# A change to a kernel

A Trainium2 kernel in raw Bass for eight cores. Each change is traced through the code before it is run; then its result is given, and at the end why.

## The inputs

From the reference program:

~~~python
kernel_name = 'mk_prb_d1_jaxref_2048_062567'
def setup_inputs(seed: int = 0):
    np.random.seed(seed)
    _w = jnp.asarray
    def _L0_attn_setup():
        import jax, jax.numpy as jnp
        import numpy as np
        N_HEAD = 16
        RMS_EPS = 1.1920929e-07
        def _rotate_half(u):
            u1 = u[..., ::2]
            u2 = u[..., 1::2]
            return jnp.stack((-u2, u1), axis=-1).reshape(u.shape)
        def _rope_sin_cos(T, D):
            inv_freq = 1.0 / 10000.0 ** (jnp.arange(0, D, 2, dtype=jnp.float32) / D)
            t = jnp.arange(T, dtype=jnp.float32)
            freqs = t[:, None] * inv_freq[None, :]
            sin = jnp.repeat(jnp.sin(freqs), 2, axis=-1)
            cos = jnp.repeat(jnp.cos(freqs), 2, axis=-1)
            return (sin[None, None], cos[None, None])
        def _rms_norm(u):
            return u * jax.lax.rsqrt(jnp.mean(u * u, axis=-1, keepdims=True) + RMS_EPS)
        key = jax.random.key(seed)
        k1, k2, k3 = jax.random.split(key, 3)
        B, T, C = (2, 2048, 2048)
        x = jax.random.normal(k1, (B, T, C), dtype=jnp.float32)
        W_qkv = jax.random.normal(k2, (3 * C, C), dtype=jnp.float32) * 0.02
        W_o = jax.random.normal(k3, (C, C), dtype=jnp.float32) * 0.02
        return {'x': x, 'W_qkv': W_qkv, 'W_o': W_o}
    _L0_attn_in = _L0_attn_setup()
    def _L0_ffn_setup():
        import jax, jax.numpy as jnp
        import numpy as np
        NUM_EXPERTS = 32
        TOP_K = 4
        HIDDEN = 2048
        INTER = 768
        key = jax.random.key(seed)
        k1, k2, k3, k4 = jax.random.split(key, 4)
        hidden_states = jax.random.normal(k1, (4, 512, HIDDEN), dtype=jnp.float32)
        gate = jax.random.normal(k2, (HIDDEN, NUM_EXPERTS), dtype=jnp.float32) * 0.02
        gate_up_proj = jax.random.normal(k3, (NUM_EXPERTS, HIDDEN, 2 * INTER), dtype=jnp.float32) * 0.02
        down_proj = jax.random.normal(k4, (NUM_EXPERTS, INTER, HIDDEN), dtype=jnp.float32) * 0.02
        return {'hidden_states': hidden_states, 'gate': gate, 'gate_up_proj': gate_up_proj, 'down_proj': down_proj}
    _L0_ffn_in = _L0_ffn_setup()
    _d = {
        "L0_attn_x": _L0_attn_in["x"],
        "L0_attn_W_qkv": _L0_attn_in["W_qkv"],
        "L0_attn_W_o": _L0_attn_in["W_o"],
        "L0_ffn_gate": _L0_ffn_in["gate"],
        "L0_ffn_gate_up_proj": _L0_ffn_in["gate_up_proj"],
        "L0_ffn_down_proj": _L0_ffn_in["down_proj"],
    }
    _x0 = _d["L0_attn_x"]
    _d["L0_attn_x"] = jax.random.normal(jax.random.fold_in(jax.random.key(seed), 1), (4, 2048, 2048), dtype=_x0.dtype)
    del _x0
    return _d
~~~

## The kernel

This version passes the check below. Parts that the changes do not touch are left out, as marked.

~~~python
import numpy as np
import ml_dtypes
import concourse.bass as bass
import concourse.mybir as mybir
from concourse.bass_utils import run_bass_kernel_spmd
F32 = mybir.dt.float32
BF16 = mybir.dt.bfloat16
U32 = mybir.dt.uint32
I32 = mybir.dt.int32
AF = mybir.ActivationFunctionType
ALU = mybir.AluOpType
AX = mybir.AxisListType
P = 128
D = 2048
H = 16
HD = 128
TOWN = 1024
TSEQ = 2048
NE = 32
FI = 768
KD = D // P
KF = FI // P
NT = TOWN // P
NTS = TSEQ // P
NB = 2 * NE
NPC = 6
# ... lines 27 to 32 stand in the diff
SB_BASE = 16512
SB_TOP = 229344
def attention_steps():
    out = []
    for p in range(H // 2):
# ... lines 38 to 72 stand in the diff
ENTS = [en for g in range(2) for en in ENTS if en[0] == g]
NEN = len(ENTS)
GEND = [max(t for t in range(NEN) if ENTS[t][0] == g) for g in range(2)]
MASKED = [en[3] for en in ENTS]
NMASK = sum(MASKED)
def bank_uses():
    m, a, f = {}, {}, {}
    nm, na, nf = 0, [0, 0, 0, 0], [0, 0, 0, 0]
    for i in range(NTS):
        for half in range(2):
            m["LN", i, half] = (nm % 4, nm // 4)
            nm += 1
    for kind, u, v in SCHED:
        keys = {"TX": [("TX", u, 0), ("TX", u, 1)], "GU": [("GU", u, v)], "HT": [("HT", u, 0)],
                "DN": [("DN", u, 2 * v), ("DN", u, 2 * v + 1)]}.get(kind, [])
        for key in keys:
            m[key] = (nm % 4, nm // 4)
            nm += 1
        fixed = []
        if kind == "V":
            fixed = [(("V", u, v), v % 2)]
# ... lines 94 to 102 stand in the diff
            a[key] = (b, na[b])
            na[b] += 1
            if key[0] not in ("AV", "DE"):
                nf[b] += 1
                f[key] = nf[b]
    return m, a, f
MU, AU, AF_COUNT = bank_uses()
GU_ORDER = [(u, v) for kind, u, v in SCHED if kind == "GU"]
def build_nc():
    nc = bass.Bass("TRN2", target_bir_lowering=False)
    x_d = nc.dram_tensor("x_tiles", [NTS, P, D], F32, kind="ExternalInput")
# ... lines 114 to 119 left out
    rope_d = nc.dram_tensor("rope", [2, P, TSEQ], BF16, kind="ExternalInput")
    mask_d = nc.dram_tensor("maskm", [2, P, P], BF16, kind="ExternalInput")
    constb_d = nc.dram_tensor("constb", [4, P, P], BF16, kind="ExternalInput")
    fconst_d = nc.dram_tensor("fconst", [P, 8], F32, kind="ExternalInput")
    ao_d = nc.dram_tensor("ao_scr", [H, P, TOWN], BF16)
    xn_d = nc.dram_tensor("xn_scr", [TOWN, D], BF16)
    tab_d = nc.dram_tensor("tab_scr", [P * NB, 4], U32)
    y4_d = [nc.dram_tensor(f"y4_scr{i}", [4 * TOWN, D // 2], F32) for i in range(2)]
    out_d = nc.dram_tensor("out", [NT, P, D], F32, kind="ExternalOutput")
    def at(name, shape, dtype, off):
        esz = {BF16: 2, F32: 4, U32: 4, I32: 4}[dtype]
        nbytes = int(np.prod(shape[1:])) * esz
        assert SB_BASE + off + nbytes <= SB_TOP, (name, off, nbytes)
        return nc.alloc_sbuf_tensor_at(name, shape, dtype, offset=SB_BASE + off)
    xnT = at("xnT", [P, KD * TSEQ], BF16, 0)
# ... lines 135 to 141 stand in the diff
    vbuf = at("vbuf", [P, NTS * 256], BF16, AT)
    kf = at("kf", [P, TSEQ], BF16, AT + 8192)
    qf = at("qf", [P, TOWN], BF16, AT + 12288)
    q_sb = [at(f"q_sb{i}", [P, 512], BF16, AT + 14336 + i * 1024) for i in range(2)]
    qa = [at(f"qa{i}", [P, 512], F32, AT + 16384 + i * 2048) for i in range(2)]
    attnT = [at(f"attnT{i}", [P, 512], BF16, AT + 16384 + i * 1024) for i in range(4)]
    qb = at("qb", [P, 512], F32, AT + 20480)
    rbln = at("rbln", [P, 512], F32, AT + 22528)
    rstd = at("rstd", [P, 512], BF16, AT + 24576)
    rope = at("rope_sb", [P, 2 * TSEQ], BF16, AT + 25600)
    attn_out = at("attn_out", [P, H * TOWN], BF16, AT)
    C0 = AT + 33792
    atst = [at(f"atst{i}", [P, 512], BF16, C0 + i * 1024) for i in range(2)]
    M0 = C0 + 2048
    xT = [at(f"xT{i}", [P, D], BF16, M0 + i * 4096) for i in range(2)]
    yb = [at(f"yb{i}", [P, D // 2], F32, M0 + 8192 + i * 4096) for i in range(2)]
    xg = at("xg", [P, D], BF16, M0 + 16384)
    hb = [at(f"hb{i}", [P, FI], BF16, M0 + 20480 + i * 1536) for i in range(2)]
# ... lines 160 to 170 stand in the diff
    onesb2d = at("onesb2d", [P, P], BF16, C1 + 512)
    trib = at("trib", [P, P], BF16, C1 + 768)
    maskm = at("maskm_sb", [P, 2 * P], BF16, C1 + 1024)
# ... lines 174 to 180 stand in the diff
    gateb = at("gateb", [P, KD * 32], BF16, C1 + 4352)
    RT = AT + 8192
    r_w = at("r_w", [P, 256], F32, RT)
    r_eq = at("r_eq", [P, 256], F32, RT + 1024)
# ... lines 185 to 205 left out
    ES = ExitStack()
    PM = [ES.enter_context(nc.psum_tensor(f"PM{i}", [P, 512], F32)) for i in range(4)]
    PA = [ES.enter_context(nc.psum_tensor(f"PA{i}", [P, 512], F32)) for i in range(4)]
    PMb = [t[:].bitcast(BF16) for t in PM]
    sem = lambda n: ES.enter_context(nc.semaphore(n))
    m_full = [sem(f"m_full{i}") for i in range(4)]
    m_free = [sem(f"m_free{i}") for i in range(4)]
    a_full = [sem(f"a_full{i}") for i in range(4)]
# ... lines 214 to 222 stand in the diff
    rt_pe = sem("rt_pe")
    rt_sub = sem("rt_sub")
    rt_ex = sem("rt_ex")
    rt_m = sem("rt_m")
# ... lines 227 to 245 left out
    r_in = [sem(f"r_in{i}") for i in range(NR)]
    rx_in = [sem(f"rx_in{i}") for i in range(NR)]
# ... lines 248 to 250 left out
    y_sc = [sem("y_sc0"), sem("y_sc1")]
    y4_in = [sem(f"y4_in{i}") for i in range(4)]
    cmb_dve = sem("cmb_dve")
    out_st = sem("out_st")
    def xcols(k, c0, n):
        return xnT[:, k * TSEQ + c0: k * TSEQ + c0 + n]
    def x_half(half, i):
        return xnT[:].rearrange("p (k t) -> p k t", t=TSEQ)[:, 8 * half:8 * half + 8, i * P:(i + 1) * P]
    def half_in(bank):
        return PMb[bank].rearrange("p (k t) -> p k t", t=P)
# ... lines 261 to 270 left out
    def m_read(engine, *key):
        bank, n = MU[key]
        engine.wait_ge(m_free[bank], n + 1)
    def a_filled(engine, *key):
        engine.wait_ge(a_full[AU[key][0]], AF_COUNT[key])
    def a_read(engine, *key):
        bank, n = AU[key]
        engine.wait_ge(a_free[bank], n + 1)
    def pe_ln(tensor, i):
        tensor.wait_ge(ln_out, i + 1)
        for half in range(2):
            bank, n = MU["LN", i, half]
            if n:
                tensor.wait_ge(m_free[bank], n)
# ... lines 285 to 288 left out
            tr.then_inc(m_full[bank], 1)
    def pe_x_ready(tensor, i):
        for half in range(2):
            m_read(tensor, "LN", i, half)
    def pe_logits(tensor):
        tensor.wait_ge(gate_in, 16)
        for tb in range(NT):
# ... lines 296 to 306 left out
    def pe_v(tensor, p, tt):
        bank, n = AU["V", p, tt]
# ... lines 309 to 312 left out
        if n:
            tensor.wait_ge(a_free[bank], n)
# ... lines 315 to 321 left out
    def pe_perm(tensor, h, t):
        tensor.wait_ge(qk_ev, 6 * h + t + 1)
        tensor.matmul(out=PA[AU["Q", h, t][0]][:], lhsT=permb[:], rhs=q_sb[t % 2][:],
                      start=True, stop=True).then_inc(perm_pe, 1)
    def pe_ssq(tensor, h, t):
        bank, n = AU["SS", h, t]
        if n:
            tensor.wait_ge(a_free[bank], n)
        tensor.wait_ge(sq_act, 6 * h + t + 1)
# ... lines 331 to 337 stand in the diff
            tensor.wait_ge(w_in[w % NW], w_count(w))
        bank, n = AU["Q", h, t]
        if n:
            tensor.wait_ge(a_free[bank], n)
        tg = t if t < 2 else t - 2
        for k in range(KD):
# ... lines 344 to 351 stand in the diff
        if masked:
            tensor.wait_ge(mk_dve, mask_count(h, t))
        else:
            bank, n = AU["SC", h, t]
            tensor.wait_ge(a_free[bank], n + 1)
        (ab, an), (db, dn) = AU["AV", h, g], AU["DE", h, g]
        if first:
            if an:
                tensor.wait_ge(a_free[ab], an)
            if dn:
                tensor.wait_ge(a_free[db], dn)
        tensor.matmul(out=PA[ab][:, c0:512], lhsT=vbuf[:, kt * 256 + (h % 2) * P: kt * 256 + (h % 2 + 1) * P],
                      rhs=attnT[t % 4][:, c0:512], start=first, stop=last, skip_group_check=True)
        tensor.matmul(out=PA[db][:, c0:512], lhsT=onesb2d[:], rhs=attnT[t % 4][:, c0:512],
                      start=first, stop=last, skip_group_check=True).then_inc(av_pe, 1)
# ... lines 367 to 381 stand in the diff
        bank, n = AU["W", og, tb]
        tensor.wait_ge(a_free[bank], n)
        for c in range(H):
            w = w_piece("W", og, c // 4)
            if tb == 0 and c % 4 == 0:
                tensor.wait_ge(w_in[w % NW], w_count(w))
            mm = tensor.matmul(out=PA[bank][:], lhsT=attn_out[:, c * TOWN + tb * P: c * TOWN + (tb + 1) * P],
# ... lines 389 to 391 left out
    def pe_tx(tensor, b):
        tensor.wait_ge(xg_in, 16 * (b + 1))
        for half in range(2):
            bank, n = MU["TX", b, half]
            tensor.wait_ge(m_free[bank], n)
# ... lines 397 to 400 left out
            tr.then_inc(m_full[bank], 1)
    def pe_piece_in(tensor, b, i):
        n = NPC * (b // 2) + i
        if b % 2:
            tensor.wait_ge(rx_in[n % NR], 16 * (n // NR + 1))
        else:
            tensor.wait_ge(r_in[n % NR], 16 * (n // NR + 1))
        return ring[n % NR]
    def pe_gu(tensor, b, i):
        buf = pe_piece_in(tensor, b, i)
        if i == 0:
            m_read(tensor, "TX", b, 0)
            m_read(tensor, "TX", b, 1)
        bank, n = MU["GU", b, i]
        tensor.wait_ge(m_free[bank], n)
# ... lines 416 to 418 left out
        mm.then_inc(m_full[bank], 1)
    def pe_ht(tensor, b):
        for i in range(4):
            m_read(tensor, "GU", b, i)
        bank, n = MU["HT", b, 0]
        tensor.wait_ge(m_free[bank], n)
        for j in range(KF):
            tr = tensor.transpose(out=PMb[bank][:, j * P:(j + 1) * P], in_=hb[b % 2][:, j * P:(j + 1) * P],
                                  identity=identb[:])
        tr.then_inc(m_full[bank], 1)
    def pe_dn(tensor, b, i):
        buf = pe_piece_in(tensor, b, 4 + i)
        if i == 0:
            m_read(tensor, "HT", b, 0)
        for c in range(2):
            bank, n = MU["DN", b, 2 * i + c]
            tensor.wait_ge(m_free[bank], n)
            for j in range(KF):
                mm = tensor.matmul(out=PM[bank][:], lhsT=hT[:, j * P:(j + 1) * P],
                                   rhs=buf[:, j * 1024 + c * 512: j * 1024 + (c + 1) * 512],
# ... lines 439 to 452 stand in the diff
        for kind, u, v in SCHED:
            if kind == "V":
                pe_v(tensor, u, v)
# ... lines 456 to 469 stand in the diff
                pe_tx(tensor, u)
            elif kind == "GU":
                pe_gu(tensor, u, v)
            elif kind == "HT":
# ... lines 474 to 476 left out
    def act_square(scalar, h, t):
        scalar.wait_ge(sum_dve, 6 * h + t + 1)
        scalar.activation(out=q_sb[t % 2][:], in_=qa[t % 2][:], func=AF.Square).then_inc(sq_act, 1)
    def act_rstd(scalar, h, t):
        bank, n = AU["SS", h, t]
        a_filled(scalar, "SS", h, t)
        scalar.activation(out=rbln[:], in_=PA[bank][:], func=AF.Ln,
                          bias=fconst[:, 1:2], scale=1.0 / HD).then_inc(a_free[bank], 1)
        if 6 * h + t >= 1:
            scalar.wait_ge(qk_out, 6 * h + t)
        if t == 0 and h >= 1:
            a_read(scalar, "AV", h - 1, 1)
        scalar.drain()
# ... lines 490 to 506 stand in the diff
            if t >= 4:
                scalar.wait_ge(av_pe, NEN * h + t - 3)
            scalar.activation(out=attnT[t % 4][:, c0:512], in_=PA[bank][:, c0:512],
                              func=AF.Exp).then_inc(a_free[bank], 1)
    def act_sf(scalar, h, g):
        bank, n = AU["DE", h, g]
        scalar.wait_ge(av_pe, NEN * h + GEND[g] + 1)
        scalar.drain()
        scalar.activation(out=rbln[:], in_=PA[bank][:], func=AF.Ln).then_inc(a_free[bank], 1)
        if g == 1:
            a_read(scalar, "AV", h, 0)
        scalar.drain()
        scalar.activation(out=rstd[:], in_=rbln[:], func=AF.Exp, scale=-1.0).then_inc(den_rb, 1)
    def act_gu(scalar, b, i, q):
# ... lines 521 to 524 left out
        scalar.activation(out=s[:], in_=gs[q % 2][:], func=AF.Exp, scale=-1.0)
        scalar.drain()
        scalar.activation(out=s[:], in_=s[:], func=AF.Ln, bias=fconst[:, 4:5])
        scalar.drain()
        scalar.activation(out=s[:], in_=s[:], func=AF.Exp, scale=-1.0).then_inc(silu_act, 1)
    def act_dn(scalar, b, i):
        bank, n = MU["DN", b, 2 * i]
        scalar.wait_ge(m_full[bank], n + 1)
        if b >= 1:
            scalar.wait_ge(y_sc[i], 16 * b)
# ... lines 535 to 567 stand in the diff
        for kind, u, v in SCHED:
            if kind == "V":
                bank, n = AU["V", u, v]
                a_filled(scalar, "V", u, v)
                scalar.copy(out=vbuf[:, v * 512:(v + 1) * 512], in_=PA[bank][:]).then_inc(a_free[bank], 1)
            elif kind == "Q":
                if (u, v) == (0, 0):
# ... lines 575 to 587 stand in the diff
                scalar.copy(out=xT[u % 2][:, 8 * P:16 * P], in_=PMb[bank]).then_inc(m_free[bank], 1)
            elif kind == "GU":
                act_gu(scalar, u, v, q)
                q += 1
            elif kind == "DN":
# ... lines 593 to 599 left out
    def route_top4(vector):
# ... lines 601 to 631 left out
        for tb in range(NT):
            vector.drain()
            add = vector.tensor_tensor(out=r_mc[:, (tb + 1) * 32:(tb + 2) * 32], in0=r_mc[:, tb * 32:(tb + 1) * 32],
                                       in1=r_m[:, tb * 32:(tb + 1) * 32], op=ALU.add)
        add.then_inc(rt_m, 1)
# ... lines 637 to 643 left out
    def route_places(vector):
# ... lines 645 to 658 left out
        for n in range(5):
            st = 1 << n
# ... lines 661 to 720 left out
        vector.tensor_scalar(out=r_f[1][:], in0=r_f[1][:], scalar1=2.0, scalar2=1.0, op0=ALU.mult, op1=ALU.add)
        vector.scalar_tensor_tensor(out=r_f[2][:], in0=r_e4[:], scalar=2.0, in1=r_f[2][:], op0=ALU.mult, op1=ALU.add)
# ... lines 723 to 725 left out
        vector.tensor_tensor(out=r_f[1][:], in0=r_f[1][:], in1=r_f[3][:], op=ALU.mult)
        vector.tensor_scalar(out=r_i[3][:], in0=r_i[1][:], scalar1=127, scalar2=None, op0=ALU.bitwise_and)
        vector.drain()
        vector.tensor_tensor(out=r_f[2][:], in0=r_f[1][:], in1=r_f[2][:], op=ALU.add)
        vector.tensor_copy(out=r_f[0][:], in_=r_i[3][:])
        vector.drain()
        vector.scalar_tensor_tensor(out=rowi[:], in0=r_f[0][:], scalar=float(NB), in1=r_f[2][:],
# ... lines 733 to 761 stand in the diff
        vector.drain()
        vector.tensor_tensor(out=qa[t % 2][:], in0=q_sb[t % 2][:], in1=rope[:, tg * 512:(tg + 1) * 512],
                             op=ALU.mult)
    def dve_rot(vector, h, t):
        tg = t if t < 2 else t - 2
        bank, n = AU["Q", h, t]
        vector.wait_ge(perm_pe, 6 * h + t + 1)
        vector.tensor_tensor(out=qb[:], in0=PA[bank][:], in1=rope[:, TSEQ + tg * 512:TSEQ + (tg + 1) * 512],
                             op=ALU.mult).then_inc(a_free[bank], 1)
        vector.drain()
        vector.tensor_add(out=qa[t % 2][:], in0=qa[t % 2][:], in1=qb[:]).then_inc(sum_dve, 1)
    def dve_norm(vector, h, t):
        dst, c0 = (qf, t * 512) if t < 2 else (kf, (t - 2) * 512)
        vector.wait_ge(ss_rstd, 6 * h + t + 1)
        vector.drain()
# ... lines 777 to 789 stand in the diff
                bank, n = AU["SC", h, t]
                vector.wait_ge(a_free[bank], n + 1)
                vector.tensor_mul(out=attnT[t % 4][:, c0:c0 + P], in0=attnT[t % 4][:, c0:c0 + P],
                                  in1=maskm[:, half * P:(half + 1) * P]).then_inc(mk_dve, 1)
    def dve_sf(vector, h, g):
        bank, n = AU["AV", h, g]
# ... lines 796 to 798 left out
        vector.tensor_tensor(out=atst[g][:], in0=PA[bank][:], in1=rstd[:],
                             op=ALU.mult).then_inc(a_free[bank], 1)
    def dve_gate(vector, b, i, q):
        bank, n = MU["GU", b, i]
        vector.wait_ge(m_full[bank], n + 1)
        vector.tensor_scalar(out=gs[q % 2][:], in0=PM[bank][:, 0:192], scalar1=-80.0, scalar2=None,
                             op0=ALU.max).then_inc(gs_dve, 1)
    def dve_hidden(vector, b, i, q):
        bank, n = MU["GU", b, i]
        vector.wait_ge(silu_act, q + 1)
        vector.drain()
        vector.tensor_tensor(out=gs[q % 2][:], in0=gs[q % 2][:], in1=sl[q % 2][:], op=ALU.mult)
        vector.drain()
        vector.tensor_tensor(out=hb[b % 2][:, i * 192:(i + 1) * 192], in0=gs[q % 2][:],
                             in1=PM[bank][:, 192:384], op=ALU.mult).then_inc(m_free[bank], 1)
    def dve_dn(vector, b, i):
        bank, n = MU["DN", b, 2 * i + 1]
        vector.wait_ge(m_full[bank], n + 1)
        if b >= 1:
            vector.wait_ge(y_sc[i], 16 * b)
# ... lines 819 to 831 stand in the diff
        for kind, u, v in SCHED:
# ... lines 833 to 858 stand in the diff
                vector.tensor_copy(out=xT[u % 2][:, 0:8 * P], in_=PMb[bank]).then_inc(m_free[bank], 1)
            elif kind == "GU":
                dve_gate(vector, u, v, q)
                q += 1
                late = (kind, u, v)
            elif kind == "HT":
                bank, n = MU["HT", u, 0]
                vector.wait_ge(m_full[bank], n + 1)
# ... lines 867 to 883 stand in the diff
        if e == NE - 1 and i >= 4:
            gpsimd.indirect_dma_start(
                out=ring[n % NR][:], out_offset=None, in_=wall_d[:],
                in_offset=bass.IndirectOffsetOnAxis(ap=widx[:, i * 33 + NE:i * 33 + NE + 1], axis=0),
                bounds_check=bound[NE * NPC * P], oob_is_err=False).then_inc(r_in[n % NR], 16)
        else:
            gpsimd.dma_start(out=ring[n % NR][:],
                             in_=wall_d[n * P:(n + 1) * P, :]).then_inc(r_in[n % NR], 16)
    def load_other(gpsimd, n):
        e, i = n // NPC, n % NPC
        gpsimd.indirect_dma_start(
            out=ring[n % NR][:], out_offset=None, in_=wall_d[:],
            in_offset=bass.IndirectOffsetOnAxis(ap=widx[:, i * 33 + e:i * 33 + e + 1], axis=0),
            bounds_check=bound[NE * NPC * P], oob_is_err=False).then_inc(rx_in[n % NR], 16)
    def load_w(gpsimd, w):
        gpsimd.dma_start(out=wring[w % NW][:], in_=watt_d[w]).then_inc(w_in[w % NW], 16)
# ... lines 900 to 904 left out
    def scatter_y(gpsimd, b, i):
        m_read(gpsimd, "DN", b, 2 * i)
        m_read(gpsimd, "DN", b, 2 * i + 1)
        gpsimd.indirect_dma_start(
            out=y4_d[i][:], out_offset=bass.IndirectOffsetOnAxis(ap=tabS[:, 4 * b + 1:4 * b + 2], axis=0),
            in_=yb[i][:], in_offset=None,
            bounds_check=bound[4 * TOWN], oob_is_err=False).then_inc(y_sc[i], 16)
    def w_ended(kind, u, v):
        if kind == "V" and v == NTS // 2 - 1:
# ... lines 914 to 916 left out
        if kind == "W" and v == NT - 1:
            return [w_piece("W", u, i) for i in range(4)]
        return []
    def run_gpsimd(gpsimd):
        for rows in (TOWN, 4 * TOWN, P * NB, NE * NPC * P):
# ... lines 922 to 932 stand in the diff
            gpsimd.indirect_dma_start(
# ... lines 934 to 943 stand in the diff
        gpsimd.wait_ge(xs_st[1], 16 * (NT // 2))
        for half in range(2):
            bank, n = MU["LN", NTS - 2, half]
            gpsimd.wait_ge(m_full[bank], n + 1)
        gather_x(gpsimd, 0)
        late = None
        for kind, u, v in SCHED:
            if late is not None and kind not in ("TX", "HT"):
                scatter_y(gpsimd, late[0], late[1])
                late = None
            if kind in ("V", "Q", "W"):
# ... lines 955 to 960 left out
            elif kind == "TX":
                bank, n = MU["TX", u, 1]
                if u + 1 < NB:
                    gpsimd.wait_ge(m_full[bank], n + 1)
                    gather_x(gpsimd, u + 1)
            elif kind in ("GU", "DN"):
                piece = NPC * (u // 2) + (v if kind == "GU" else 4 + v)
                bank, n = MU[("GU", u, v) if kind == "GU" else ("DN", u, 2 * v + 1)]
                gpsimd.wait_ge(m_full[bank], n + 1)
                if u % 2 == 0:
                    load_other(gpsimd, piece)
                elif piece + NR < NE * NPC:
                    load_piece(gpsimd, piece + NR)
                if kind == "DN":
# ... lines 975 to 992 stand in the diff
            for g in range(2):
                a_read(sync, "AV", h, g)
                sync.dma_start(out=ao_d[h][:, g * 512:(g + 1) * 512], in_=atst[g][:]).then_inc(at_st[g], 16)
        sync.dma_start(out=resid[:].rearrange("p (tb d) -> p tb d", d=D),
                       in_=x_d[:].rearrange("tb p d -> p tb d")[:, 0:NT, :]).then_inc(res_in, 16)
        sync.wait_ge(at_st[0], 16 * H)
# ... lines 999 to 1020 stand in the diff
            block.tensor(run_tensor)
            block.vector(run_vector)
            block.scalar(run_scalar)
            block.gpsimd(run_gpsimd)
    return nc
def own_rows(c):
    return c // 2, [2 * b + c % 2 for b in range(NT)]
def _host_tables():
# ... lines 1029 to 1031 left out
    rope, masks = {}, {}
    for par in (0, 1):
        blocks = [2 * b + par for b in range(NT)] + [2 * b + 1 - par for b in range(NT)]
        pos = np.concatenate([np.arange(B * P, (B + 1) * P) for B in blocks]).astype(np.float64)
        fr = invr[:, None] * pos[None, :]
        rope[par] = np.stack([np.cos(fr), np.sin(fr)]).astype(ml_dtypes.bfloat16)
# ... lines 1038 to 1044 left out
    fconst = np.tile(np.array([[LN_EPS, RMS_EPS, -0.5 * np.log(HD), 0.0, 1.0, 0.0, 0.0, 0.0]],
# ... lines 1046 to 1060 left out
    for og in range(4):
# ... lines 1062 to 1076 left out
def make_in_maps(L0_attn_x, L0_attn_W_qkv, L0_attn_W_o, L0_ffn_gate,
# ... lines 1078 to 1084 left out
    rope, masks, constb, fconst = _host_tables()
# ... lines 1086 to 1107 left out
~~~

## The check

Each version is built for the chip and then run in the instruction-level simulator with its race detector on. The run must end, and the outputs must be finite and agree with the reference within bounds. A version can fail by a data race, a semaphore race, a deadlock, NaN or inf, wrong values, a read of memory that it has not written, or a refusal by the build. The simulator fills memory that was never written with NaN and refuses most reads of bytes that still belong to an earlier tile. The race detector takes semaphore waits and drains, with what follows from them, as order. Queue order serves between TensorE's matmuls and transposes, except in the row-tile case below; on another engine it does not order a compute instruction's write after an earlier compute instruction's read, whatever the distance. It also counts as data races, when nothing orders them, two engines on one PSUM bank and 32-partition quadrant, reads included; two matmuls from different row tiles of one tiling mode into one bank and quadrant; and two Pool instructions in which different Q7 cores both read or both write the same 16 partitions, the cores being counted from each operand's start partition. A wait on an engine's compute instruction covers its earlier compute instructions. Most reads of SBUF or PSUM bytes last written under another tensor's name are refused, padding included.

## Change 1, to the kernel above

~~~diff
--- before.py
+++ after.py
@@ -27,6 +27,7 @@
 PW = 6144
 NR = 5
 NW = 4
+NX = 9
 FAR = 1 << 20
 LN_EPS = 1e-5
 RMS_EPS = 1.1920929e-07
@@ -38,35 +39,41 @@
         out += [("V", p, tt) for tt in range(NTS // 2)]
         for h in (2 * p, 2 * p + 1):
             out += [("Q", h, t) for t in range(6)] + [("QP", h, 0), ("QS", h, 0)]
-            out += [("S", h, 0), ("S", h, 1), ("SF", h, 0)]
-            out += [("S", h, c) for c in range(2, 6)] + [("SF", h, 1)]
-    out += [("W", og, tb) for og in range(4) for tb in range(NT)]
+            out += [("S", h, c) for c in range(NSC)] + [("SF", h, 0)]
     return out
+def output_steps():
+    return [("W", og, tb) for og in range(4) for tb in range(NT)]
 def piece_step(b, i):
     return ("GU", b, i) if i < 4 else ("DN", b, i - 4)
 def expert_steps():
     out = [("TX", 0, 0)]
     for e in range(NE):
         m, x = 2 * e, 2 * e + 1
-        for i in range(NPC):
-            out.append(piece_step(m, i))
-            if i == 0:
-                if e > 0:
-                    out.append(("DN", m - 1, 1))
-            else:
-                if i == 1:
-                    out.append(("TX", x, 0))
-                if i == 5:
-                    if e + 1 < NE:
-                        out.append(("TX", m + 2, 0))
-                    out.append(("HT", x, 0))
-                out.append(piece_step(x, i - 1))
-            if i == 3:
-                out.append(("HT", m, 0))
-    out.append(("DN", NB - 1, 1))
-    return out
+        out.append(piece_step(m, 0))
+        if e > 0:
+            out.append(("DN", m - 1, 1))
+        out += [("TX", x, 0), piece_step(m, 1), piece_step(x, 0), piece_step(m, 2), piece_step(x, 1),
+                piece_step(m, 3), piece_step(x, 2), ("HT", m, 0), piece_step(m, 4), piece_step(x, 3),
+                piece_step(m, 5)]
+        if e + 1 < NE:
+            out.append(("TX", m + 2, 0))
+        out += [("HT", x, 0), piece_step(x, 4)]
+    return out + [("DN", NB - 1, 1)]
+LEAD = 16
+SPARE = 8
 def schedule():
-    return attention_steps() + expert_steps()
+    att, exp = attention_steps(), expert_steps()
+    slots = [i for i, st in enumerate(exp) if st[0] != "TX"][:-SPARE]
+    out, pos = list(att[:LEAD]), LEAD
+    for i, st in enumerate(exp):
+        out.append(st)
+        if st[0] != "TX" and i <= slots[-1]:
+            upto = LEAD + -(-(slots.index(i) + 1) * (len(att) - LEAD) // len(slots))
+            out += att[pos:upto]
+            pos = upto
+    assert pos == len(att)
+    return out + output_steps()
+NSC = 12
 SCHED = schedule()
 ENTS = [(g, half * NT + i, max(0, (i - 4 * g) * P), i >= 4 * g)
         for g in range(2) for i in range(4 * g + 4) for half in range(2)]
@@ -94,9 +101,9 @@
         elif kind == "Q":
             fixed = [(("Q", u, v), v % 2), (("SS", u, v), 2 + v % 2)]
         elif kind == "S":
-            fixed = [(("SC", u, t), t % 2) for t in range(4 * v, 4 * v + 4)]
+            fixed = [(("SC", u, t), t % 2) for t in (2 * v, 2 * v + 1)]
         elif kind == "SF":
-            fixed = [(("AV", u, v), 2), (("DE", u, v), 3)]
+            fixed = [((key, u, g), b) for g in range(2) for key, b in (("AV", 2), ("DE", 3))]
         elif kind == "W":
             fixed = [(("W", u, v), (u * NT + v) % 4)]
         for key, b in fixed:
@@ -135,7 +142,6 @@
     resid = at("resid", [P, NT * D], F32, 0)
     RING = 65536
     ring = [at(f"ring{i}", [P, PW], BF16, RING + i * 12288) for i in range(NR)]
-    y4b = [at(f"y4b{i}", [P, 2 * D], F32, RING + i * 16384) for i in range(4)]
     WR = RING + NR * 12288
     wring = [at(f"wring{i}", [P, 2048], BF16, WR + i * 4096) for i in range(NW)]
     AT = WR + NW * 4096
@@ -160,11 +166,11 @@
     hT = at("hT", [P, FI], BF16, M0 + 23552)
     gs = [at(f"gs{i}", [P, 192], F32, M0 + 25088 + i * 768) for i in range(2)]
     sl = [at(f"sl{i}", [P, 192], F32, M0 + 26624 + i * 768) for i in range(2)]
-    xstage = [at("xstage0", [P, D], F32, M0), at("xstage1", [P, D], F32, M0 + 8192),
-              at("xstage2", [P, D], F32, RING + 4 * 12288)]
-    lnsq = at("lnsq", [P, D], F32, WR + 8192)
-    lnjunk = at("lnjunk", [P, D], F32, AT)
+    y4b = [at(f"y4b{i}", [P, 2 * D], F32, RING + i * 16384 if i < 3 else M0) for i in range(4)]
+    xstage = [at(f"xstage{i}", [P, D], F32, RING + i * 8192 if i < 7 else M0 + (i - 7) * 8192) for i in range(NX)]
     xn_tmp = [at("xn_tmp0", [P, D], BF16, M0 + 16384), at("xn_tmp1", [P, D], BF16, M0 + 20480)]
+    lnst = [at(f"lnst{i}", [P, 24], F32, C0 + i * 96) for i in range(2)]
+    lnrow = [at(f"lnrow{i}", [P, 8], F32, C0 + 256 + i * 32) for i in range(4)]
     C1 = M0 + 28160
     identb = at("identb", [P, P], BF16, C1)
     permb = at("permb", [P, P], BF16, C1 + 256)
@@ -174,7 +180,6 @@
     tabS = at("tabS", [P, 4 * NB], U32, C1 + 1536)
     widx = at("widx", [P, 6 * 33], U32, C1 + 2560)
     rtc = at("rtc_sb", [P, 64], F32, C1 + 3360)
-    lnrow = [at(f"lnrow{i}", [P, 4], F32, C1 + 3616 + i * 32) for i in range(2)]
     fconst = at("fconst_sb", [P, 8], F32, C1 + 3680)
     pay = at("pay", [P, 128], U32, C1 + 3712)
     rowi = at("rowi", [P, 32], U32, C1 + 4224)
@@ -214,9 +219,10 @@
     a_free = [sem(f"a_free{i}") for i in range(4)]
     c_const = sem("c_const")
     c_rope = sem("c_rope")
-    x_in = [sem(f"x_in{i}") for i in range(3)]
+    c_id = sem("c_id")
+    c_fc = sem("c_fc")
+    x_in = [sem(f"x_in{i}") for i in range(NX)]
     ln_mean = sem("ln_mean")
-    ln_rstd = sem("ln_rstd")
     ln_out = sem("ln_out")
     xs_st = [sem("xs_st0"), sem("xs_st1")]
     gate_in = sem("gate_in")
@@ -331,7 +337,9 @@
         tensor.matmul(out=PA[bank][:], lhsT=onesb2d[:], rhs=q_sb[t % 2][:],
                       start=True, stop=True).then_inc(a_full[bank], 1)
     def pe_q(tensor, h, t):
-        if t > 0:
+        if t >= 2:
+            pe_ssq(tensor, h, t - 2)
+        if t >= 1:
             pe_perm(tensor, h, t - 1)
         w = w_piece("Q" if t < 2 else "K", h, 0)
         if t in (0, 2):
@@ -344,8 +352,6 @@
             mm = tensor.matmul(out=PA[bank][:], lhsT=wring[w % NW][:, k * HD:(k + 1) * HD],
                                rhs=xcols(k, tg * 512, 512), start=(k == 0), stop=(k == KD - 1))
         mm.then_inc(a_full[bank], 1)
-        if t > 0:
-            pe_ssq(tensor, h, t - 1)
     def pe_av(tensor, h, t):
         g, kt, c0, masked = ENTS[t]
         first, last = t == 0 or ENTS[t - 1][0] != g, t == GEND[g]
@@ -367,15 +373,16 @@
     def pe_s(tensor, h, c):
         if c == 0:
             tensor.wait_ge(qk_out, 6 * (h + 1))
-        for t in range(4 * c, 4 * c + 4):
+        for t in (2 * c, 2 * c + 1):
+            if c >= 1:
+                pe_av(tensor, h, t - 2)
+        for t in (2 * c, 2 * c + 1):
             g, kt, c0, masked = ENTS[t]
             bank, n = AU["SC", h, t]
             tensor.wait_ge(a_free[bank], n)
             tensor.matmul(out=PA[bank][:, c0:512], lhsT=kf[:, kt * P:(kt + 1) * P],
                           rhs=qf[:, g * 512 + c0:(g + 1) * 512],
                           start=True, stop=True, skip_group_check=True).then_inc(a_full[bank], 1)
-            if t >= 2 and ENTS[t - 2][0] == g:
-                pe_av(tensor, h, t - 2)
     def pe_w(tensor, og, tb):
         if (og, tb) == (0, 0):
             tensor.wait_ge(ao_in, 16)
@@ -439,14 +446,15 @@
                                    start=(j == 0), stop=(j == KF - 1))
             mm.then_inc(m_full[bank], 1)
     def run_tensor(tensor):
-        tensor.wait_ge(c_const, 16 * 6)
+        tensor.wait_ge(c_id, 16)
         for i in range(NTS):
             pe_ln(tensor, i)
-            if i == 8:
+            if i == 9:
                 pe_x_ready(tensor, 6)
                 pe_x_ready(tensor, 7)
                 pe_logits(tensor)
-            if i == 11:
+            if i == 12:
+                tensor.wait_ge(c_const, 16 * 4)
                 pe_ranks(tensor)
         pe_x_ready(tensor, NTS - 2)
         pe_x_ready(tensor, NTS - 1)
@@ -456,14 +464,15 @@
             elif kind == "Q":
                 pe_q(tensor, u, v)
             elif kind == "QP":
+                pe_ssq(tensor, u, 4)
                 pe_perm(tensor, u, 5)
             elif kind == "QS":
                 pe_ssq(tensor, u, 5)
             elif kind == "S":
                 pe_s(tensor, u, v)
             elif kind == "SF":
-                pe_av(tensor, u, GEND[v] - 1)
-                pe_av(tensor, u, GEND[v])
+                pe_av(tensor, u, NEN - 2)
+                pe_av(tensor, u, NEN - 1)
             elif kind == "W":
                 pe_w(tensor, u, v)
             elif kind == "TX":
@@ -490,17 +499,17 @@
         scalar.activation(out=rstd[:], in_=rbln[:], func=AF.Exp, scale=-0.5,
                           bias=(fconst[:, 2:3] if t < 2 else fconst[:, 3:4])).then_inc(ss_rstd, 1)
     def act_q(scalar, h, t):
-        if t > 0:
+        if t >= 2:
+            act_rstd(scalar, h, t - 2)
+        if t >= 1:
             act_square(scalar, h, t - 1)
         bank, n = AU["Q", h, t]
         a_filled(scalar, "Q", h, t)
-        if t >= 2:
-            a_filled(scalar, "SS", h, t - 2)
         scalar.copy(out=q_sb[t % 2][:], in_=PA[bank][:]).then_inc(qk_ev, 1)
-        if t > 0:
-            act_rstd(scalar, h, t - 1)
     def act_s(scalar, h, c):
-        for t in range(4 * c, 4 * c + 4):
+        if 2 * c == GEND[0] + 1:
+            act_sf(scalar, h, 0)
+        for t in (2 * c, 2 * c + 1):
             g, kt, c0, masked = ENTS[t]
             bank, n = AU["SC", h, t]
             a_filled(scalar, "SC", h, t)
@@ -535,33 +544,39 @@
         scalar.activation(out=yb[i][:, 0:512], in_=PM[bank][:], func=AF.Copy,
                           scale=tabS[:, 4 * b + 2:4 * b + 3].bitcast(F32)).then_inc(m_free[bank], 1)
     def run_scalar(scalar):
-        scalar.dma_start(out=identb[:], in_=constb_d[0]).then_inc(c_const, 16)
-        scalar.dma_start(out=fconst[:], in_=fconst_d[:]).then_inc(c_const, 16)
+        scalar.dma_start(out=identb[:], in_=constb_d[0]).then_inc(c_id, 16)
+        scalar.dma_start(out=fconst[:], in_=fconst_d[:]).then_inc(c_fc, 16)
+        scalar.dma_start(out=trib[:], in_=constb_d[3]).then_inc(c_const, 16)
+        scalar.dma_start(out=onesb2d[:], in_=constb_d[2]).then_inc(c_const, 16)
         scalar.dma_start(out=permb[:], in_=constb_d[1]).then_inc(c_const, 16)
-        scalar.dma_start(out=onesb2d[:], in_=constb_d[2]).then_inc(c_const, 16)
-        scalar.dma_start(out=trib[:], in_=constb_d[3]).then_inc(c_const, 16)
         scalar.dma_start(out=maskm[:].rearrange("p (j t) -> p j t", t=P),
                          in_=mask_d[:].rearrange("j p t -> p j t")).then_inc(c_const, 16)
-        scalar.dma_start(out=rope[:, 0:TSEQ], in_=rope_d[0]).then_inc(c_rope, 16)
-        scalar.dma_start(out=rope[:, TSEQ:2 * TSEQ], in_=rope_d[1]).then_inc(c_rope, 16)
-        scalar.wait_ge(c_const, 16 * 6)
+        scalar.wait_ge(c_fc, 16)
         for i in range(NTS + 1):
             if i < NTS:
-                row = lnrow[i % 2]
+                row = lnrow[i % 4]
                 scalar.wait_ge(ln_mean, i + 1)
-                scalar.activation(out=lnsq[:], in_=xstage[i % 3][:], func=AF.Square,
-                                  bias=row[:, 1:2], accum_out=row[:, 2:3])
+                scalar.activation(out=row[:, 3:4], in_=row[:, 1:2], func=AF.Ln, bias=fconst[:, 0:1])
                 scalar.drain()
-                scalar.activation(out=row[:, 3:4], in_=row[:, 2:3], func=AF.Ln,
-                                  bias=fconst[:, 0:1], scale=1.0 / D)
+                scalar.activation(out=row[:, 3:4], in_=row[:, 3:4], func=AF.Exp, scale=-0.5)
                 scalar.drain()
-                scalar.activation(out=row[:, 3:4], in_=row[:, 3:4], func=AF.Exp,
-                                  scale=-0.5).then_inc(ln_rstd, 1)
-            if i >= 1:
+                scalar.activation(out=row[:, 4:5], in_=row[:, 2:3], func=AF.Copy, scale=row[:, 3:4])
+                if i >= 2:
+                    bank, n = MU["LN", i - 2, 1]
+                    scalar.wait_ge(m_full[bank], n + 1)
+                    if i - 2 < NT:
+                        scalar.wait_ge(xs_st[i % 2], 16 * ((i - 2) // 2 + 1))
+                scalar.drain()
+                scalar.activation(out=xn_tmp[i % 2][:], in_=xstage[i % NX][:], func=AF.Identity,
+                                  bias=row[:, 4:5], scale=row[:, 3:4]).then_inc(ln_out, 1)
+                if i == NTS - 2:
+                    scalar.dma_start(out=rope[:, 0:TSEQ], in_=rope_d[0]).then_inc(c_rope, 16)
+                    scalar.dma_start(out=rope[:, TSEQ:2 * TSEQ], in_=rope_d[1]).then_inc(c_rope, 16)
+            if i >= 1 and (i - 1) % 2:
                 bank, n = MU["LN", i - 1, 1]
                 scalar.wait_ge(m_full[bank], n + 1)
                 scalar.copy(out=x_half(1, i - 1), in_=half_in(bank)).then_inc(m_free[bank], 1)
-            if i == 11:
+            if i == 12:
                 scalar.wait_ge(rt_sub, 1)
                 scalar.activation(out=r_w[:], in_=r_w[:], func=AF.Exp).then_inc(rt_ex, 1)
         q = 0
@@ -575,13 +590,14 @@
                     scalar.wait_ge(rt_tab, 1)
                 act_q(scalar, u, v)
             elif kind == "QP":
+                act_rstd(scalar, u, 4)
                 act_square(scalar, u, 5)
             elif kind == "QS":
                 act_rstd(scalar, u, 5)
             elif kind == "S":
                 act_s(scalar, u, v)
             elif kind == "SF":
-                act_sf(scalar, u, v)
+                act_sf(scalar, u, 1)
             elif kind == "TX":
                 bank, n = MU["TX", u, 1]
                 scalar.wait_ge(m_full[bank], n + 1)
@@ -733,29 +749,22 @@
                                     op0=ALU.mult, op1=ALU.add).then_inc(rt_tab, 1)
     def dve_ln(vector, i):
         if i < NTS:
-            row = lnrow[i % 2]
-            vector.wait_ge(x_in[i % 3], 16 * (i // 3 + 1))
-            vector.tensor_scalar(out=lnjunk[:], in0=xstage[i % 3][:], scalar1=1.0, scalar2=None,
-                                 op0=ALU.mult, op1=ALU.add, accum_out=row[:, 0:1])
-            vector.drain()
-            vector.tensor_scalar(out=row[:, 1:2], in0=row[:, 0:1], scalar1=-1.0 / D, scalar2=None,
+            row = lnrow[i % 4]
+            vector.wait_ge(x_in[i % NX], 16 * (i // NX + 1))
+            if i >= 4:
+                vector.wait_ge(ln_out, i - 3)
+            for c in range(4):
+                vector.bn_stats(out=lnst[i % 2][:, 6 * c:6 * c + 6], in_=xstage[i % NX][:, c * 512:(c + 1) * 512])
+            vector.drain()
+            vector.bn_aggr(out=row[:, 0:2], in_=lnst[i % 2][:])
+            vector.drain()
+            vector.tensor_scalar(out=row[:, 2:3], in0=row[:, 0:1], scalar1=-1.0, scalar2=None,
                                  op0=ALU.mult).then_inc(ln_mean, 1)
-        if 1 <= i <= NTS:
-            j = i - 1
-            row = lnrow[j % 2]
-            vector.wait_ge(ln_rstd, j + 1)
-            if j >= 2:
-                bank, n = MU["LN", j - 2, 1]
+        if i >= 2:
+            for half in range(2 - (i - 2) % 2):
+                bank, n = MU["LN", i - 2, half]
                 vector.wait_ge(m_full[bank], n + 1)
-                if j - 2 < NT:
-                    vector.wait_ge(xs_st[j % 2], 16 * ((j - 2) // 2 + 1))
-            vector.drain()
-            vector.tensor_scalar(out=xn_tmp[j % 2][:], in0=xstage[j % 3][:], scalar1=row[:, 1:2],
-                                 scalar2=row[:, 3:4], op0=ALU.add, op1=ALU.mult).then_inc(ln_out, 1)
-        if i >= 2:
-            bank, n = MU["LN", i - 2, 0]
-            vector.wait_ge(m_full[bank], n + 1)
-            vector.tensor_copy(out=x_half(0, i - 2), in_=half_in(bank)).then_inc(m_free[bank], 1)
+                vector.tensor_copy(out=x_half(half, i - 2), in_=half_in(bank)).then_inc(m_free[bank], 1)
     def dve_cos(vector, h, t):
         tg = t if t < 2 else t - 2
         vector.wait_ge(qk_ev, 6 * h + t + 1)
@@ -777,13 +786,13 @@
         vector.tensor_tensor(out=dst[:, c0:c0 + 512], in0=qa[t % 2][:], in1=rstd[:],
                              op=ALU.mult).then_inc(qk_out, 1)
     def dve_q(vector, h, t):
+        if t >= 1:
+            dve_rot(vector, h, t - 1)
         if t >= 2:
             dve_norm(vector, h, t - 2)
-        if t >= 1:
-            dve_rot(vector, h, t - 1)
         dve_cos(vector, h, t)
     def dve_s(vector, h, c):
-        for t in range(4 * c, 4 * c + 4):
+        for t in (2 * c, 2 * c + 1):
             g, kt, c0, masked = ENTS[t]
             if masked:
                 half = kt // NT
@@ -819,13 +828,28 @@
         vector.tensor_scalar(out=yb[i][:, 512:1024], in0=PM[bank][:],
                              scalar1=tabS[:, 4 * b + 2:4 * b + 3].bitcast(F32), scalar2=None,
                              op0=ALU.mult).then_inc(m_free[bank], 1)
+    def dve_w(vector, og, tb):
+        bank, n = AU["W", og, tb]
+        a_filled(vector, "W", og, tb)
+        cols = slice(tb * D + og * 512, tb * D + og * 512 + 512)
+        vector.tensor_tensor(out=resid[:, cols], in0=resid[:, cols], in1=PA[bank][:],
+                             op=ALU.add).then_inc(a_free[bank], 1)
+    def dve_sum(vector, s):
+        half, tb = s // NT, s % NT
+        vector.wait_ge(y4_in[s % 4], 16 * (s // 4 + 1))
+        cols = slice(tb * D + half * 1024, tb * D + half * 1024 + 1024)
+        for j in range(4):
+            vector.drain()
+            add = vector.tensor_tensor(out=resid[:, cols], in0=resid[:, cols],
+                                       in1=y4b[s % 4][:, j * 1024:(j + 1) * 1024], op=ALU.add)
+        add.then_inc(cmb_dve, 1)
     def run_vector(vector):
-        for i in range(12):
+        for i in range(13):
             dve_ln(vector, i)
         route_top4(vector)
-        dve_ln(vector, 12)
+        dve_ln(vector, 13)
         route_places(vector)
-        for i in range(13, NTS + 2):
+        for i in range(14, NTS + 2):
             dve_ln(vector, i)
         vector.wait_ge(c_rope, 32)
         q, late = 0, None
@@ -833,26 +857,30 @@
             if late is not None:
                 if late[0] == "GU":
                     dve_hidden(vector, late[1], late[2], q - 1)
+                elif late[0] == "QS":
+                    dve_norm(vector, late[1], 5)
                 else:
                     dve_sf(vector, late[1], late[2])
                 late = None
             if kind == "Q":
                 dve_q(vector, u, v)
             elif kind == "QP":
+                dve_rot(vector, u, 5)
                 dve_norm(vector, u, 4)
-                dve_rot(vector, u, 5)
+            elif kind == "QS":
+                late = (kind, u)
             elif kind == "S":
-                if v == 0:
-                    dve_norm(vector, u, 5)
                 dve_s(vector, u, v)
+                if 2 * v == GEND[0] + 1:
+                    late = ("SF", u, 0)
+            elif kind == "SF":
+                late = ("SF", u, 1)
             elif kind == "W":
-                bank, n = AU["W", u, v]
                 if (u, v) == (0, 0):
                     vector.wait_ge(res_in, 16)
-                a_filled(vector, "W", u, v)
-                cols = slice(v * D + u * 512, v * D + u * 512 + 512)
-                vector.tensor_tensor(out=resid[:, cols], in0=resid[:, cols], in1=PA[bank][:],
-                                     op=ALU.add).then_inc(a_free[bank], 1)
+                dve_w(vector, u, v)
+                if u % 2:
+                    dve_sum(vector, (u // 2) * NT + v)
             elif kind == "TX":
                 bank, n = MU["TX", u, 0]
                 vector.wait_ge(m_full[bank], n + 1)
@@ -867,17 +895,6 @@
                 vector.tensor_copy(out=hT[:], in_=PMb[bank][:, 0:FI]).then_inc(m_free[bank], 1)
             elif kind == "DN":
                 dve_dn(vector, u, v)
-            elif kind == "SF":
-                late = (kind, u, v)
-        for s in range(2 * NT):
-            tb, half = s // 2, s % 2
-            vector.wait_ge(y4_in[s % 4], 16 * (s // 4 + 1))
-            cols = slice(tb * D + half * 1024, tb * D + half * 1024 + 1024)
-            for j in range(4):
-                vector.drain()
-                add = vector.tensor_tensor(out=resid[:, cols], in0=resid[:, cols],
-                                           in1=y4b[s % 4][:, j * 1024:(j + 1) * 1024], op=ALU.add)
-            add.then_inc(cmb_dve, 1)
     bound = {}
     def load_piece(gpsimd, n):
         e, i = n // NPC, n % NPC
@@ -922,11 +939,16 @@
             bound[rows] = gpsimd.to_reg(rows - 1)
         gpsimd.dma_start(out=gateb[:].rearrange("p (k o) -> p k o", o=32),
                          in_=gate_d[:].rearrange("(k p) o -> p k o", p=P)).then_inc(gate_in, 16)
-        gpsimd.wait_ge(x_in[1], 16 * 3)
+        gpsimd.wait_ge(x_in[12 - NX], 16 * 2)
         load_w(gpsimd, 0)
         load_w(gpsimd, 1)
-        for n in range(NR - 1):
+        gpsimd.wait_ge(x_in[15 - NX], 16 * 2)
+        for n, tiles in enumerate((11, 12, 14, 15)):
+            gpsimd.wait_ge(ln_out, tiles)
             load_piece(gpsimd, n)
+            if n == 1:
+                load_w(gpsimd, 2)
+                load_w(gpsimd, 3)
         gpsimd.wait_ge(tab_pre, 16)
         gpsimd.wait_ge(rt_tab, 1)
         for m in range(32):
@@ -934,10 +956,7 @@
                 out=tab_d[:], out_offset=bass.IndirectOffsetOnAxis(ap=rowi[:, m:m + 1], axis=0),
                 in_=pay[:, 4 * m:4 * m + 4], in_offset=None,
                 bounds_check=bound[P * NB], oob_is_err=False).then_inc(tab_sc, 16)
-        gpsimd.wait_ge(ln_rstd, NTS)
         gpsimd.wait_ge(ln_out, NTS)
-        load_w(gpsimd, 2)
-        load_w(gpsimd, 3)
         load_piece(gpsimd, NR - 1)
         gpsimd.wait_ge(tab_in, 16)
         gpsimd.wait_ge(xs_st[0], 16 * (NT // 2))
@@ -975,18 +994,21 @@
                     late = (u, v)
         if late is not None:
             scatter_y(gpsimd, late[0], late[1])
+    def store_half(sync, s):
+        half, tb = s // NT, s % NT
+        sync.dma_start(out=out_d[tb][:, half * 1024:(half + 1) * 1024],
+                       in_=resid[:, tb * D + half * 1024:tb * D + (half + 1) * 1024]).then_inc(out_st, 16)
     def run_sync(sync):
-        for i in range(3):
+        for i in range(NX):
             sync.dma_start(out=xstage[i][:], in_=x_d[i]).then_inc(x_in[i], 16)
         sync.dma_start(out=tab_d[:], in_=tab0_d[:]).then_inc(tab_pre, 16)
         sync.dma_start(out=rtc[:], in_=rtc_d[:]).then_inc(rt_in, 16)
         sync.dma_start(out=pay[:], in_=tokc_d[:]).then_inc(rt_in, 16)
-        for i in range(NTS):
+        for i in range(NT):
             sync.wait_ge(ln_out, i + 1)
-            if i < NT:
-                sync.dma_start(out=xn_d[i * P:(i + 1) * P, :], in_=xn_tmp[i % 2][:]).then_inc(xs_st[i % 2], 16)
-            if i + 3 < NTS:
-                sync.dma_start(out=xstage[i % 3][:], in_=x_d[i + 3]).then_inc(x_in[i % 3], 16)
+            if i + NX < NTS:
+                sync.dma_start(out=xstage[i][:], in_=x_d[i + NX]).then_inc(x_in[i], 16)
+            sync.dma_start(out=xn_d[i * P:(i + 1) * P, :], in_=xn_tmp[i % 2][:]).then_inc(xs_st[i % 2], 16)
         sync.wait_ge(tab_sc, 16 * 32)
         sync.dma_start(out=tabS[:], in_=tab_d[:].rearrange("(p b) f -> p (b f)", p=P)).then_inc(tab_in, 16)
         for h in range(H):
@@ -999,22 +1021,23 @@
         sync.wait_ge(at_st[1], 16 * H)
         sync.dma_start(out=attn_out[:].rearrange("p (h t) -> p h t", t=TOWN),
                        in_=ao_d[:].rearrange("h p t -> p h t")).then_inc(ao_in, 16)
-        for i in range(2):
-            sync.wait_ge(y_sc[i], 16 * NB)
-        a_filled(sync, "W", 3, NT - 1)
+        bank, n = MU["DN", NB - 1, 3]
+        sync.wait_ge(m_full[bank], n + 1)
         for s in range(2 * NT):
+            half, tb = s // NT, s % NT
+            if tb == 0:
+                sync.wait_ge(y_sc[half], 16 * NB)
             if s >= 4:
                 sync.wait_ge(cmb_dve, s - 3)
             sync.dma_start(out=y4b[s % 4][:],
-                           in_=y4_d[s % 2][:].rearrange("(n p j) f -> n p (j f)", p=P, j=4)[s // 2]
+                           in_=y4_d[half][:].rearrange("(n p j) f -> n p (j f)", p=P, j=4)[tb]
                            ).then_inc(y4_in[s % 4], 16)
-            if s >= 4 and s % 2 == 1:
-                tb = (s - 4) // 2
-                sync.dma_start(out=out_d[tb], in_=resid[:, tb * D:(tb + 1) * D]).then_inc(out_st, 16)
-        for tb in range(NT - 2, NT):
-            sync.wait_ge(cmb_dve, 2 * tb + 2)
-            sync.dma_start(out=out_d[tb], in_=resid[:, tb * D:(tb + 1) * D]).then_inc(out_st, 16)
-        sync.wait_ge(out_st, 16 * NT)
+            if s >= 4:
+                store_half(sync, s - 4)
+        for s in range(2 * NT - 4, 2 * NT):
+            sync.wait_ge(cmb_dve, s + 1)
+            store_half(sync, s)
+        sync.wait_ge(out_st, 16 * 2 * NT)
     with ES:
         with nc.Block() as block:
             block.sync(run_sync)
~~~

### Trace

1. Hunks in order.
- Constants: `NX = 9`.
- Schedule: S becomes 12 chunks of two entries; SF is one step; attention is interleaved with experts after `LEAD = 16`; the W steps go last.
- `bank_uses`: AV/DE of both groups are registered at SF.
- Memory: `y4b[3]` moves to M0; `xstage` grows to nine slots (seven over the ring, two at M0); `lnst` and `lnrow` move to C0; `lnsq` and `lnjunk` go.
- Semaphores: `c_id` and `c_fc` are new; `ln_rstd` goes.
- PE, ACT, DVE: Q/SS one step later; LN by `bn_stats`/`bn_aggr`, with normalisation on ACT.
- Pool: ring loads gated on `ln_out`.
- Sync: LN loop ends at NT; y4 loads go half by half; stores are half rows.

2. Schedule deadlocks. The first 16 attention steps are V 0..7, Q 0..5, QP, QS. For Q at t=5, PE runs `pe_ssq(3)`, `pe_perm(4)`, then the projection. ACT runs rstd(3), square(4), copy(5). DVE runs rot(4), norm(3), cos(5). perm(4) needs `qk_ev` of copy(4), made one step earlier. square(4) needs rot(4), which needs perm(4). rstd(3) needs `qk_out` of norm(2), done in the previous DVE step. QP and QS finish 4 and 5, and norm(5) is `late`, run at the next DVE step. No cycle.

3. Is `q_sb[t % 2]` overwritten while ssq(t-2) reads it? The dropped `a_filled(SS, t - 2)` has its counterpart in `act_rstd(scalar, h, t - 2)`, now ahead of the copy, which waits for that same fill. For t = 0 and 1, QP and QS of the previous head do it. `qa[t % 2]` is rewritten by cos(t) after norm(t-2), with a `vector.drain()` between. Both uses are ordered.

4. S and SF. ENTS holds 8 + 16 = 24 entries, so 12 chunks fit and `GEND[0]` = 7. At c=4 PE runs av(6), av(7), then scores 8 and 9. ACT enters `act_sf(h, 0)` first, waiting on `av_pe` 24h+8, which those avs supply. DVE runs sf(0) as `late` at its next step, freeing banks 2 and 3 before av(8) in c=5. Could `act_sf(h, 0)` overwrite `rstd` under norm(5)? `pe_s` c=0 waits `qk_out, 6 * (h + 1)`, so every av, and hence `av_pe`, follows norm(5). Ordered.

5. LN data. Sync refills slot i with tile i+9 (i=0..6) after `ln_out` i+1; ACT's Identity is the last reader, and DVE's stats precede it through `ln_mean`. `lnrow[i % 4]` is rewritten from i=4 after `ln_out, i - 3`, so tile i-4 is finished. `xn_tmp[i % 2]` waits for `m_full` of (i-2, half 1) and for the store: i=2 asks 16, i=9 asks `xs_st[1]` 16*4 = 64, which is tile 7. `lnst` reuse on DVE has drains between. `bn_stats` takes 512 elements and writes six; four groups make the 24 columns. Written before read throughout.

6. Ring over xstage. ring0 covers bytes 0..12288, slots 0 and 1, last tiles 9 and 10: it waits for 11. ring1 reaches slot 2, tile 11: 12. ring2 covers 24576..36864, slots 3 and 4, tile 13: 14. ring3 reaches slot 5, tile 14: 15. ring4 starts at 49152, slot 6, tile 15: `ln_out, NTS`. Each threshold is exact.

7. LN progress. PE at tile 12 needs the banks of tile 10 back, given by `dve_ln(12)`. ACT at i=12 waits `rt_sub` after issuing Identity(12), so PE can finish tile 12. Logits after tile 9 need tiles 6 and 7, copied out by `dve_ln(8)`, `dve_ln(9)` and ACT at i=8. `pe_ranks` needs only `route_top4` and the six-to-four `c_const` count, which matches the four DMAs left on it. No cycle shows in the printed lines; the routing bodies are left out.

8. Tail arithmetic. `dve_sum` runs when u is odd: u=1 gives s=0..7 (half 0, after og 0 and 1), u=3 gives s=8..15. The drain in its loop follows `dve_w`. `store_half(s - 4)` sits behind `cmb_dve, s - 3`, and later W writes touch the other half's columns. The stores total 16, which matches the last wait.

9. What does `y4b[3]` overwrite? Its offset is M0 and its size 4096*4 = 16384 bytes, so M0..M0+16384. That covers `xT[0]`, `xT[1]`, `yb[0]` (M0+8192..12288) and `yb[1]` (M0+12288..16384). It is first loaded at s=3, where half = 3 // 8 = 0. The last waits in front of that DMA on sync: `at_st`, `m_full` for `("DN", NB - 1, 3)`, and `y_sc[0]` at 16*64 from `if tb == 0` at s=0. The `cmb_dve` wait begins at s=4, and `y_sc[1]` is waited for only at s=8.

10. Who still uses `yb[1]` then? The last expert step is DN(63,1). Its PE completion raises `m_full`, which is exactly what sync waits for. Only after that do ACT write `yb[1][:, 0:512]` and DVE `yb[1][:, 512:1024]`. Pool then runs `scatter_y(63, 1)` at the first W step, reading `yb[1]` and raising `y_sc[1]`. Does `y_sc[0]` = 1024 cover any of it? Its last increment comes from `scatter_y(63, 0)`, issued at the head of Pool's DN(63,1) step, before its `m_full` wait for that DN. So it covers neither the evacuation nor the second scatter.

11. Could another wait close it? `m_full` proves the PE finished, which settles `ring` and `xT` reads, but not the readers of that bank. The DMA page states that DMAs through the same engines are not ordered except by their completion semaphores, and that semaphore, `y_sc[1]`, is missing here. The write of `y4b[3]` is thus unordered with ACT's and DVE's writes of `yb[1]` and with the scatter's read. The old version waited for both `y_sc` before any y4 load; that wait was split by half while the buffer was placed over `yb`.

12. The other tail buffers: `y4b[0..2]` lie on the first 49152 ring bytes, whose last matmul reader is before that `m_full`; they are ordered. `yb[0]` is covered by `y_sc[0]`.

13. Weighing: no earlier fault appears in the printed lines through LN, attention or experts. The unordered access to `yb[1]` exists on every schedule, since no semaphore chain links it. Wrong or stale values would be a consequence only on some timings. Forecast: a data race on SBUF, DMA into `y4b[3]` against `yb[1]`.

Verdict before the run: it fails with a data race (chance of passing: 5 in 100).

### Result

The version failed with a data race.

~~~text
RaceCondition: Single-core race (core 0)
WRITE(y4b3_87) without proper synchronization with prior op READ(yb1_75) that updates y_sc1 to 1024, but this WRITE only waited on y_sc1 >= 1008. Both are SDMA packets (numbered per (queue, engine) ring, over the whole run, in the order their producers registered them): prior is packets on SWDGE queue 0 (qPoolDynamic) engines 0,1,2,3,4,5,6,7,8,9,10,11,12,13,14,15 (#660 on engine 0); current is packets on HWDGE queue of SP (qSPDynamicHW) engines 0,1,2,3,4,5,6,7,8,9,10,11,12,13,14,15 (#65 on engine 0): different DMA queues, and nothing but a waited semaphore orders packets across queues. Remedy: [cut]
Prior Instruction I-27008 :  PL DMACopy out=[dt.float32@y4_scr1_set:[[1024, 4096], [1, 1024]]] in=[dt.float32@yb1_75_set:[[1024, 128], [1, 1024]], dt.uint32@tabS_110_set+253:[[256, 128], [1, 1]], R[Pool_val_4095_25585]] queue=qPoolDynamic mode=Copy oob_is_err=False cce_op=AluOpType.bypass single_packet=False ant_dge_precooked=False  update:S[y_sc1]+=16
Current Instruction I-262 :  SP DMACopy out=[dt.float32@y4b3_87_set:[[4096, 128], [1, 4096]]] in=[dt.float32@y4_scr0_set+1572864:[[4096, 128], [1, 4096]]] queue=qSPDynamicHW mode=Copy oob_is_err=True cce_op=AluOpType.bypass single_packet=False ant_dge_precooked=True  update:S[y4_in3]+=16
~~~

## Trying a fix

Steps 9 to 11 found this: y4b3_87, loaded at s=3 (offset 1572864 is tb=3), overwrites yb1_75 under the last scatter. That scatter raises y_sc1 from 1008 to 1024; the load needs 1024. Sync must wait there; moving the buffer would need other space.

~~~diff
--- before.py
+++ after.py
@@ -1028,4 +1028,6 @@
             if tb == 0:
                 sync.wait_ge(y_sc[half], 16 * NB)
+            if s == 3:
+                sync.wait_ge(y_sc[1], 16 * NB)
             if s >= 4:
                 sync.wait_ge(cmb_dve, s - 3)
~~~

A count of 1024 on `y_sc[1]` completes every read of `yb[1]`, and `scatter_y(63, 1)` waits through `m_read` for both evacuations. The first three loads still need only `y_sc[0]`. Pool issues that scatter at the head of its first W step, and DVE first needs `y4_in[3]` at W(1, 3), so no cycle is added. The remaining risk is a second fault in the tail, which the stopped run never checked; the printed counts there agree. Chance of passing: 87 in 100.

The patched version passed the check.

The run confirms that the wait before the fourth load removes the race; the patched version was not run on a chip, and the run does not test the hunks of change 1 one by one. The patch cures the fault. It gives up the overlap of load s=3 with the last scatter of `yb[1]`; loads 0 to 2 keep it. The `y_sc[1]` wait at s=8 now repeats one already met.

"The first three loads still need only `y_sc[0]`" is false: sync also waits before them for `m_full` of `("DN", NB - 1, 3)`.

## Why change 1 failed

Deciding rule, as the message puts it: nothing but a waited semaphore orders packets across queues; the Trainium skill's DMA page names the first DMA's completion semaphore. The kernel before the change waited for both `y_sc` before any y4 load and kept all `y4b` off `yb`. A chip could scatter overwritten rows (not run).

The trace in hindsight. The forecast before change 1 was right. Steps 9 to 11 decided it.

Step 4, "freeing banks 2 and 3", is false: `dve_sf` frees AV bank 2, while DE bank 3 is freed by ACT in `act_sf`.

Step 10, "Only after that do ACT write", is false for ACT: `act_dn` waits for `m_full` of `("DN", b, 2 * i)`, here index 2, not the index 3 that sync awaits. DVE awaits index 3. ACT's write stays unordered with the load.

Step 7's claim about what `pe_ranks` needs rested on left-out lines.

Step 8's "later W writes touch the other half's columns" is false as worded: after sum s=0, W(1, 1) still writes half 0, but of tb=1. The stores are safe because each `tb` has its own columns of `resid`, and both W writes of a half precede its sum.

Step 1 says `lnst` moves; the diff only adds it.

The result settles the scatter pair. The message does not name step 11's pairs with the ACT and DVE writes; the patched version orders them too, because `scatter_y(63, 1)` waits for both through `m_read`.

To carry over. When a buffer is moved over other buffers and a joint wait is split by phase, check for each slot's first load that every earlier access to those bytes is ordered before that load (here the scatter's read, through a wait for its completion semaphore), and not only before the phase that owns the semaphore.
